# A change to a kernel

A Trainium2 kernel in raw Bass. Each change is traced through the code before it is run; then its result is given, and at the end why.

## The inputs

From the reference program:

~~~python
kernel_name = 'mk_adj_resnorm_d2_adj_r2_ad8b26'
_drawn_inputs = setup_inputs
def setup_inputs(seed: int=0):
    np.random.seed(seed)
    _w = jnp.asarray
    def _rec_inputs():
        import jax
        import jax.numpy as jnp
        _gk = jax.random.key(seed)
        x = -9.806e-05 + 1 * jax.random.normal(jax.random.fold_in(_gk, 1), (4096, 64), jnp.float32)
        _a = jax.random.bernoulli(jax.random.fold_in(_gk, 2), 0.000976562, (4096, 4096))
        _a = jnp.logical_or(_a, jnp.swapaxes(_a, -1, -2))
        _a = jnp.logical_or(_a, jnp.eye(4096, dtype=bool))
        adj = _a.astype(jnp.int32)
        return (x, adj)
    x, adj = _rec_inputs()
    def _L0_gnn_setup():
        import jax, jax.numpy as jnp
        import numpy as np
        ALPHA = 0.2
        NEG_BIG = -9000000000000000.0
        key = jax.random.key(seed)
        k1, k2, k3, k4, k5 = jax.random.split(key, 5)
        N, M, F_in, F_out = (4096, 4096, 64, 64)
        item_embs = jax.random.normal(k1, (N, F_in), dtype=jnp.float32)
        entity_embs = jax.random.normal(k2, (M, F_in), dtype=jnp.float32)
        adj = jax.random.randint(k3, (N, M), 0, 2, dtype=jnp.int32)
        W = jax.random.normal(k4, (F_in, F_out), dtype=jnp.float32)
        a = jax.random.normal(k5, (2 * F_out, 1), dtype=jnp.float32)
        return {'item_embs': item_embs, 'entity_embs': entity_embs, 'adj': adj, 'W': W, 'a': a}
    _L0_gnn_all = _L0_gnn_setup()
    _L0_gnn_in = {k: v for k, v in _L0_gnn_all.items() if k in ('entity_embs', 'W', 'a')}
    del _L0_gnn_all
    def _L1_gnn_setup():
        import jax, jax.numpy as jnp
        import numpy as np
        N = 6144
        IN_C = 64
        OUT_C = 64
        NEG_INF = -1000000000.0
        key = jax.random.key(seed)
        k1, k2, k3, k4 = jax.random.split(key, 4)
        x = jax.random.normal(k1, (N, IN_C), dtype=jnp.float32)
        edge_index = jax.random.randint(k2, (N, N), 0, 2, dtype=jnp.int32)
        weight_w = jax.random.normal(k3, (IN_C, OUT_C), dtype=jnp.float32) * (1.0 / np.sqrt(IN_C))
        weight_a = jax.random.normal(k4, (2 * OUT_C, 1), dtype=jnp.float32) * (1.0 / np.sqrt(OUT_C))
        bias = jnp.zeros((OUT_C,), dtype=jnp.float32)
        return {'x': x, 'edge_index': edge_index, 'weight_w': weight_w, 'weight_a': weight_a, 'bias': bias}
    _L1_gnn_all = _L1_gnn_setup()
    _L1_gnn_in = {k: v for k, v in _L1_gnn_all.items() if k in ('weight_w', 'weight_a', 'bias')}
    del _L1_gnn_all
    return {'x': x, 'adj': adj, 'L0_gnn_entity_embs': _L0_gnn_in['entity_embs'], 'L0_gnn_W': _L0_gnn_in['W'], 'L0_gnn_a': _L0_gnn_in['a'], 'L1_gnn_weight_w': _L1_gnn_in['weight_w'], 'L1_gnn_weight_a': _L1_gnn_in['weight_a'], 'L1_gnn_bias': _L1_gnn_in['bias']}
def setup_inputs(seed=0):
    import zlib
    import numpy as np
    out = dict(_drawn_inputs(seed))
    spreads = {'L1_gnn_bias': (0.0, 0.1)}
    factors = {}
    for name, (base, spread) in spreads.items():
        noise = np.random.default_rng([zlib.crc32(name.encode()), seed]).standard_normal(out[name].shape)
        drawn = base * np.exp(spread * noise) if base else spread * noise
        out[name] = jnp.asarray(drawn.astype(out[name].dtype))
    for name, factor in factors.items():
        out[name] = (out[name] * factor).astype(out[name].dtype)
    return out
~~~

## The kernel

This version passes the check below. Parts that the changes do not touch are left out, as marked.

~~~python
from contextlib import ExitStack
import concourse.bass as bass
from concourse import mybir
F32 = mybir.dt.float32
BF16 = mybir.dt.bfloat16
FP8 = mybir.dt.float8e4
I8 = mybir.dt.int8
I32 = mybir.dt.int32
ALU = mybir.AluOpType
ACT = mybir.ActivationFunctionType
AX = mybir.AxisListType
P = 128
ALPHAS = (0.2, 0.01)
LN_EPS = 1e-5
ONE_AS_INT8, HALF_AS_INT8 = 56.0, 48.0
MASK_MARGIN = 60.0
WIDTHS = ((4, 8, 8, 8, 4), (4, 8, 8, 8, 4))
SEEDS = ((29, 28, 28, 26, 24), (20, 20, 20, 10, 0))
def build(nc, x, adj, E, W0, a0, W1, a1, bias, out):
    N, F = x.shape
    F1 = F + 1
    G = 32
    JT = N // P
    chunks = [(l, sum(w[:c]), w[c]) for l, w in enumerate(WIDTHS) for c in range(len(w))]
    NCH = len(chunks)
    NC = len(WIDTHS[0])
    assert all(sum(w) == JT for w in WIDTHS)
    RT = max(max(w) for w in WIDTHS)
    CW = RT * P
    HALF = N // 2
    Q = 4
    QW = N // 2
    BY_ACT = (slice(0, 4), slice(4, 12, 2), slice(20, 28, 4))
    ACT_TILES = {rt for tiles in BY_ACT for rt in range(JT)[tiles]}
    AHEAD = 2 * (WIDTHS[0][0] + 1)
    SEED_AHEAD, NARROW_SEED_AHEAD = 2, 5
    LAG, NARROW_LAG = 2, 4
    SETUP_AT = 2
    SECOND_S_AT = 16
    SAVE_ACC, PROJECT, SAVE_O, TOTALS_W = 1, 3, 4, 5
    AFTER_WIDE = dict(reciprocal=7, elu=10, sums=13, squares=17, scores=22, rows=25)
    IN_LAST = dict(add_up=6, elu=8, normalise=10, scores=15, rows=22)
    IN_FIRST = dict(reciprocal=6, elu=8, sums=10, squares=14, scores=19, rows=22, maxima=23, second=25)
    IN_LAYER_1 = dict(reciprocal=7, sums=13, squares=18)
    BEHIND_FIRST = 2
    BEFORE_LAST = (19, 20, 21, 22, 23, 26, 27, 28)
    EARLY = (3, 4, 5, 7, 11, 12, 13, 17)
    LATE_AT = 24
    GT = 4
    PB = 3
    ZB = 3
    AB = 3
    BANK = 512
    FIRSTS = (0, NC)
    LAST = NCH - 1
    BY_VECTOR = (NC - 2, LAST)
    KNOWN = JT - WIDTHS[0][-1]
    PART = WIDTHS[1][0]
    assert 2 * PART <= RT and PART // 2 * P <= 512 and max(w[0] for w in WIDTHS[1:]) == PART
    SPREAD = (NC - 2, NC - 1)
    u_scr = nc.dram_tensor("u_row_scratch", [N], BF16, kind="Internal").ap()
    s_scr = nc.dram_tensor("S_rows_scratch", [2, N], F32, kind="Internal").ap()
    with ExitStack() as ctx:
        def sb(name, shape, dt=F32):
            return ctx.enter_context(nc.sbuf_tensor(name, shape, dt))
        def sem(name):
            return ctx.enter_context(nc.semaphore(name))
# ... lines 68 to 73 left out
        PH = CW // 2 + 1
        Pm = sb("Pm", [P, 2 * PB * PH])
        VE = sb("VE", [P, JT, F])
        X = sb("X", [P, JT, F1])
        junk = sb("junk", [P, 2, QW], I8)
        D = sb("D", [P, 2, RT, P], BF16)
        identf = sb("identf", [P, P])
# ... lines 81 to 87 left out
        wbc = sb("wbc", [P, 4, F])
# ... lines 89 to 121 left out
        tanh_bias = sb("tanh_bias", [P, 1])
        acol = sb("acol", [F, 4])
        prod = Pm[:, 0:JT * F].rearrange("p (n f) -> p n f", f=F)
        spare = Pm[:, 2 * PB * PH - HALF:].bitcast(I32)
        landing_in = [H % (AB + 1) if H < 2 * WIDTHS[0][0] else (H - 2 * WIDTHS[0][0]) % AB for H in range(2 * JT)]
        def landing(H):
            return spare if landing_in[H] == AB else adj_in[:, landing_in[H], :]
        def half_before(H):
            return max((h for h in range(H) if landing_in[h] == landing_in[H]), default=-1)
        def landed(H):
            return 16 * sum(landing_in[h] == landing_in[H] for h in range(H + 1))
        columns_of_ones = Pm[:, :].rearrange("p (h c) -> p h c", c=PH)[:, :, PH - 1:PH]
        xprod = S_row[:, :, :].rearrange("p a b -> p (a b)").rearrange("p (n f) -> p n f", f=F)
        arep = tB[0:F, :, :].rearrange("p a b -> p (a b)").rearrange("p (k m) -> p k m", m=P)
        wraw = o[0:F, 0:2, 0:F]
        wT = tA[0:F, 0:2, 0:F]
        wsq = tB[:, 0:2, :]
        SUMS = PART // 2 * P + 1
        assert all(w[0] == PART and 2 * w[0] <= RT for w in WIDTHS)
        totrep = tAB[F:2 * F, RT * (F1 + F) - 2 * P:]
        zps = ctx.enter_context(nc.psum_tensor("zps", [P, ZB, CW], F32))
        acc = ctx.enter_context(nc.psum_tensor("acc", [P, 2, BANK], F32))
        w_loaded, e_loaded, x_loaded = sem("w_loaded"), sem("e_loaded"), sem("x_loaded")
        adj_landed = [sem(f"adj_landed{b}") for b in range(AB + 1)]
        S_landed = [sem("S_landed0"), sem("S_landed1")]
        u_landed = [sem(f"u_landed{c}") for c in range(NC)]
        scr_written, out_written = sem("scr_written"), sem("out_written")
        memsets, ident_done, bias_set = sem("memsets"), sem("ident_done"), sem("bias_set")
        arep_done, wT_turned, wT_saved = sem("arep_done"), sem("wT_turned"), sem("wT_saved")
        wbc_done, wbc_saved, pick_done = sem("wbc_done"), sem("wbc_saved"), sem("pick_done")
        W1p_loaded, W1p_done = sem("W1p_loaded"), sem("W1p_done")
        S_first_written, xprod_done = sem("S_first_written"), sem("xprod_done")
        S_first_landed = [sem("S_first_landed0"), sem("S_first_landed1")]
        udiag_done, uspread_done, u_saved = (
            sem(n) for n in ("udiag_done", "uspread_done", "u_saved"))
        uT_ready, uT_turned, uT_saved = (
            sem(n) for n in ("uT_ready", "uT_turned", "uT_saved"))
        ext_done, ext_turned, ext_diag_done, ext_spread, ebias_done = (
            sem(n) for n in ("ext_done", "ext_turned", "ext_diag_done", "ext_spread", "ebias_done"))
        uS_ready, uS_turned, rows_saved = sem("uS_ready"), sem("uS_turned"), sem("rows_saved")
        ones_set, totrep_saved = sem("ones_set"), sem("totrep_saved")
        totW_done, totW_saved = sem("totW_done"), sem("totW_saved")
        norm2_done, bound_done = sem("norm2_done"), sem("bound_done")
        parts_done, weights_done = sem("parts_done"), sem("weights_done")
        tanh_done, compared, max_done, D_ready = sem("tanh_done"), sem("compared"), sem("max_done"), sem("D_ready")
        turned, z_done, exp_done, pv_done = sem("turned"), sem("z_done"), sem("exp_done"), sem("pv_done")
        seed_done = sem("seed_done")
        acc_saved, proj_done, o_saved = sem("acc_saved"), sem("proj_done"), sem("o_saved")
        flag_added, rden_done, elu_in = sem("flag_added"), sem("rden_done"), sem("elu_in")
        negative_done, elu_done = sem("negative_done"), sem("elu_done")
        y_done, mean_done, sq_done, var_done = sem("y_done"), sem("mean_done"), sem("sq_done"), sem("var_done")
        rstd_done, new_done = sem("rstd_done"), sem("new_done")
        sprod_done, tprod_done = sem("sprod_done"), sem("tprod_done")
        dve_chain, pool_chain = sem("dve_chain"), sem("pool_chain")
        block = ctx.enter_context(nc.Block())
        def layer(C):
            return chunks[C][0]
        def at(what, C):
            table = IN_FIRST if C == NC else IN_LAYER_1 if layer(C) else IN_LAST if C == NC - 1 else AFTER_WIDE
            return table.get(what)
        def R(C):
            return chunks[C][2]
        def xcols(C):
            return slice(chunks[C][1], chunks[C][1] + chunks[C][2])
        def rows(C):
            return slice(chunks[C][1] * P, (chunks[C][1] + chunks[C][2]) * P)
        def written(event):
            return 32 * min(event, SPREAD[0]) + 16 * max(event - SPREAD[0], 0)
        def segments(C):
            third, first_spread = rows(2).start, rows(SPREAD[0]).start
            if C == NC:
                ends = [0, third, first_spread, KNOWN * P, N]
            elif C == NC + 1:
                ends = [0, third, KNOWN * P, N]
            else:
                ends = [0, QW, N]
            return [slice(a, b) for a, b in zip(ends, ends[1:])]
# ... lines 199 to 209 left out
        def narrow(C):
            return R(C) * P <= BANK
        def one_bank(user):
            return user[0] == "step" and narrow(user[1] // JT)
# ... lines 214 to 224 left out
        def buf(what, number):
            return place[what, number] // 2
        def mask_of(k):
            b = place["step", k]
            return zps[:, b // 2, b % 2 * BANK:b % 2 * BANK + R(k // JT) * P]
        def wait_buf(eng, what, number):
            for before, m in users_before[what, number]:
                eng.wait_ge({"step": exp_done, "sums": o_saved, "rows": rows_saved,
                             "totals W": totW_saved, "u": u_saved}[before],
                            {"rows": m + 2, "u": JT // GT + m - SPREAD[0] + 1}.get(before, m + 1))
# ... lines 235 to 245 left out
        def Pm_of(k, first, cols):
            return Pm[:, Pm_at[k] + first:Pm_at[k] + first + cols]
# ... lines 248 to 254 left out
        def seed_ahead(C):
            return NARROW_SEED_AHEAD if narrow(C) else SEED_AHEAD
        seeds_at, seeds_from = {}, 0
        for k in sorted(seeded_steps):
            C, J = k // JT, k % JT
# ... lines 260 to 262 left out
        def seeded(k):
            return k in seeded_steps
        def seeds(k):
            return sum(seeded(i) for i in range(k))
        def wait_v(eng, H):
            by_act = sum(h // 2 in ACT_TILES for h in range(H + 1))
            if H // 2 in ACT_TILES:
                eng.wait_ge(tanh_done, by_act)
            else:
                eng.wait_ge(compared, H + 1 - by_act)
        def wait_S(eng, C):
            if C < 2:
                eng.wait_ge(S_first_landed[C], 16)
            else:
                eng.wait_ge(S_landed[C % 2], 16 * (C // 2))
        def group_tiles(C):
            return 2 if R(C) > 4 else 1
        def diagonals_of(C):
            return C + 1 + (C > NC)
        def flags_of(C):
            return C + 1 + (C >= NC)
        def u_bank(g):
            return zps[:, g // 2 % ZB, g % 2 * BANK:(g % 2 + 1) * BANK]
        def stored(C):
            return 16 * (C - NC + 1)
        def halves_at(C, J):
            if C + 1 >= NC:
                return []
            first, end = max(AHEAD, 2 * chunks[C + 1][1]), 2 * (chunks[C + 1][1] + R(C + 1))
            return [h for h in range(first, end) if (h - first) * halves_within(C) // (end - first) == J]
        def halves_within(C):
            return 20 if C == NC - 2 else 27
# ... lines 295 to 315 left out
        EXT_T, EXT_S = (0, slice(0, 2)), (1, slice(2, 3))
        def ext_places(event):
            n, cols = event
            w = cols.stop - cols.start
            return w, acc[0:w, 0, 0:P], acc[:, 0, 2 * P + 4 * n:2 * P + 4 * n + w]
        def chain(eng, sem_, count):
            def link(ins):
                count[0] += 1
                ins.then_inc(sem_, 1)
                eng.wait_ge(sem_, count[0])
            return link
        @block.sync
        def _(sp):
            def load_half(H):
                if half_before(H) >= 0:
                    wait_v(sp, half_before(H))
                elif landing_in[H] == AB:
                    sp.wait_ge(ext_done, 1)
                sp.dma_start(landing(H), adj[H // 2 * P:(H // 2 + 1) * P, H % 2 * HALF:(H % 2 + 1) * HALF])\
                    .then_inc(adj_landed[landing_in[H]], 16)
            def load_S(C):
                if C >= 2:
                    sp.wait_ge(z_done, JT * (C - 1) - seeds(JT * (C - 1)))
                    sp.wait_ge(seed_done, seeds(JT * (C - 1)))
                if layer(C):
                    sp.wait_ge(scr_written, written(C - NC + 1))
                sp.dma_start(S_row[:, C % 2, 0:R(C) * P], s_scr[layer(C):layer(C) + 1, rows(C)]
                             .broadcast_to([P, R(C) * P])).then_inc(S_landed[C % 2], 16)
            def store_rows(C):
                sp.wait_ge(rows_saved, C + 2)
                if C not in SPREAD:
                    sp.dma_start(u_scr[rows(C)].rearrange("(n m) -> n m", m=P), rowsU[0:R(C), :])\
                        .then_inc(scr_written, 16)
                sp.dma_start(s_scr[1, rows(C)].rearrange("(n m) -> n m", m=P), rowsS[0:R(C), :])\
                    .then_inc(scr_written, 16)
            def load_u(C):
                wait_v(sp, 2 * JT - 3)
                sp.wait_ge(scr_written, written(max(C + 1, 2)))
                sp.dma_start(u_row[1][:, rows(C)], u_scr[rows(C)].rearrange("(one n) -> one n", one=1)
                             .broadcast_to([P, R(C) * P])).then_inc(u_landed[C], 16)
            def store_out(C):
                sp.wait_ge(new_done, C + 1)
                sp.dma_start(out[rows(C), :].rearrange("(r p) f -> p r f", p=P), tB[:, 0:R(C), :])\
                    .then_inc(out_written, 16)
            sp.dma_start(VE[:, :, :], E.rearrange("(n p) f -> p n f", p=P)).then_inc(e_loaded, 16)
            sp.dma_start(X[:, :, 0:F], x.rearrange("(n p) f -> p n f", p=P)).then_inc(x_loaded, 16)
            for H in range(AHEAD):
                load_half(H)
            for C in range(NCH):
                for J in range(JT):
                    for H in halves_at(C, J):
                        load_half(H)
                    if C == 0 and J == SECOND_S_AT:
                        sp.wait_ge(S_first_written, 16)
                        sp.dma_start(S_row[:, 1, 0:R(1) * P], s_scr[0:1, rows(1)].broadcast_to([P, R(1) * P]))\
                            .then_inc(S_first_landed[1], 16)
                if C == NC - 2:
# ... lines 373 to 388 left out
            store_out(LAST)
            sp.wait_ge(out_written, stored(LAST))
        def tiles_of(C):
            n = R(C)
            return X[:, xcols(C), 0:F], o[:, 0:n, 0:F], tA[:, 0:n, 0:F], tB[:, 0:n, :]
        def per_row(t, C):
            return t[:, 0:R(C)].unsqueeze(2).broadcast_to([P, R(C), F])
        def per_feature(t, C):
            return t.unsqueeze(1).broadcast_to([P, R(C), F])
        def add_up(eng, ns, link, C):
            n = R(C)
# ... lines 400 to 416 left out
            if C == 0:
                eng.wait_ge(x_loaded, 16)
            ns.tensor_tensor(tBf, h, xs, ALU.add).then_inc((elu_in, y_done)[layer(C)], 1)
        def normalise(eng, ns, link, C, sums, squares):
# ... lines 421 to 434 left out
        def scale(eng, ns, C):
            xs, h, tAf, tBf = tiles_of(C)
            eng.wait_ge(rstd_done, C + 1)
            ns.tensor_tensor((xs, tBf)[layer(C)], tBf, per_row(rstd, C), ALU.mult).then_inc(new_done, 1)
        def reciprocal(C):
            nc.vector.wait_ge(flag_added, C + 1)
            nc.vector.reciprocal(rden[:, 0:R(C)], o[:, 0:R(C), F]).then_inc(rden_done, 1)
        @block.gpsimd
        def _(pool):
            link = chain(pool, pool_chain, [0])
            g = nc.gpsimd
            g.memset(identf[:, :], 0.0).then_inc(ident_done, 1)
            g.memset(W1p[:, :], 0.0).then_inc(memsets, 1)
            g.memset(totW[:, F:F1], float(N)).then_inc(memsets, 1)
            g.memset(ones[:, :], 1.0).then_inc(memsets, 1)
            g.memset(onesb[:, :], 1.0).then_inc(memsets, 1)
            link(g.memset(u_unit[:, :], 1.0 / HALF_AS_INT8))
            link(g.memset(g_unit[:, :], 1.0 / 0.5))
            for tiles in BY_ACT:
                g.memset(u_unit[:, tiles], 1.0 / ONE_AS_INT8).then_inc(memsets, 1)
                g.memset(g_unit[:, tiles], 1.0).then_inc(memsets, 1)
            g.memset(mhalf[:, :], -0.5).then_inc(memsets, 1)
            g.memset(X[:, :, F:F1], 1.0).then_inc(memsets, 1)
            pool.wait_ge(ident_done, 1)
            g.affine_select(out=identf[:, :], in_=identf[:, :], compare_op=ALU.not_equal, fill=1.0,
                            base=0, pattern=[[-1, P]], channel_multiplier=1).then_inc(ident_done, 1)
            def inverse(C):
                pool.wait_ge(var_done, C + 1)
                g.tensor_tensor(rstd[:, 0:R(C)], var[:, 0:R(C)], mhalf[:, 0:R(C)], ALU.pow).then_inc(rstd_done, 1)
            pool.wait_ge(wbc_saved, 1)
            pool.wait_ge(x_loaded, 16)
            g.tensor_tensor(xprod, X[:, :, 0:F], wbc[:, 0, :].unsqueeze(1).broadcast_to([P, JT, F]), ALU.mult)\
                .then_inc(xprod_done, 1)
            pool.wait_ge(rows_saved, 1)
            pool.dma_start(s_scr[0, :].rearrange("(n m) -> n m", m=P), rowsS[:, :]).then_inc(S_first_written, 16)
            pool.wait_ge(S_first_written, 16)
            pool.dma_start(S_row[:, 0, 0:R(0) * P], s_scr[0:1, rows(0)].broadcast_to([P, R(0) * P]))\
                .then_inc(S_first_landed[0], 16)
            pool.wait_ge(memsets, 5)
            pool.wait_ge(W1p_loaded, 80)
            for half in range(2):
                at, cols = slice(half * F, half * F + F - 1), slice(half * F1, half * F1 + F)
                link(g.tensor_tensor(W1p[at, cols], W1p[at, cols], W1_first[at, :], ALU.subtract))
            for half in range(2):
                g.tensor_copy(W1p[:, half * F1 + F:(half + 1) * F1], identf[:, (half + 1) * F - 1:(half + 1) * F])\
                    .then_inc(W1p_done, 1)
            pool.wait_ge(norm2_done, 1)
            link(g.tensor_tensor(norm_inv[:, :], norm2[:, :], mhalf[:, 0:2], ALU.pow))
            g.tensor_tensor(bound[:, :], norm2[:, :], norm_inv[:, :], ALU.mult).then_inc(bound_done, 1)
            for C in range(NCH):
                if C == NC - 2:
                    pool.wait_ge(pv_done, JT * C + JT)
                    g.memset(columns_of_ones, 1.0).then_inc(ones_set, 1)
                if C in BY_VECTOR:
                    inverse(C)
                    continue
                add_up(pool, g, link, C)
                normalise(pool, g, link, C, None, None)
                inverse(C)
                scale(pool, g, C)
                if layer(C) == 0 and C not in SPREAD:
                    xs, h, tAf, tBf = tiles_of(C)
                    pool.wait_ge(new_done, C + 1)
                    g.tensor_tensor(tAf, xs, per_feature(wbc[:, 2, :], C), ALU.mult).then_inc(sprod_done, 1)
                    g.tensor_tensor(tBf, xs, per_feature(wbc[:, 3, :], C), ALU.mult).then_inc(tprod_done, 1)
        @block.scalar
        def _(act):
            a = nc.scalar
            for l, (W, weights) in enumerate(((W0, a0), (W1, a1))):
                act.dma_start(wraw[:, l, :], W).then_inc(w_loaded, 16)
                for k in range(2):
                    act.dma_start(acol[:, 2 * l + k:2 * l + k + 1], weights[k * F:(k + 1) * F, :])\
                        .then_inc(w_loaded, 16)
            act.wait_ge(memsets, 1)
            for half in range(2):
                act.dma_start(W1p[half * F:half * F + F - 1, half * F1:half * F1 + F], W1[1:F, :])\
                    .then_inc(W1p_loaded, 16)
                act.dma_start(W1p[half * F + F - 1:half * F + F, half * F1:half * F1 + F],
                              bias.rearrange("(one f) -> one f", one=1)).then_inc(W1p_loaded, 16)
            act.dma_start(W1_first[:, :], W1[0:1, :].broadcast_to([P, F])).then_inc(W1p_loaded, 16)
            def convert(H):
                act.wait_ge(adj_landed[landing_in[H]], landed(H))
                a.activation(v[:, H // 2, H % 2 * HALF:(H % 2 + 1) * HALF], landing(H), ACT.Tanh,
                             bias=tanh_bias[:, :], scale=40.0, saturate=False).then_inc(tanh_done, 1)
            def save_rows(C):
                act.wait_ge(uS_turned, C + 2)
                if C:
                    act.wait_ge(scr_written, written(C))
                else:
                    act.wait_ge(S_first_written, 16)
                if C not in SPREAD:
                    a.activation(rowsU[0:R(C), :], zps[0:R(C), buf("rows", C), 0:P], ACT.Copy)
                a.activation(rowsS[0:R(C), :], zps[0:R(C), buf("rows", C), BANK:BANK + P], ACT.Copy)\
                    .then_inc(rows_saved, 1)
            def save_u(g, sl):
                act.wait_ge(uspread_done, g + 1)
                a.activation(u_row[0][:, sl], u_bank(g)[:, 0:sl.stop - sl.start], ACT.Copy).then_inc(u_saved, 1)
            def save_spread_u(C):
                act.wait_ge(uspread_done, JT // GT + C - SPREAD[0] + 1)
                wait_v(act, 2 * JT - 3)
                a.activation(u_row[1][:, rows(C)], zps[:, buf("u", C), 0:R(C) * P], ACT.Copy).then_inc(u_saved, 1)
            def weigh_parts():
                act.wait_ge(parts_done, 1)
                a.activation(part_weight[:, :], part_weight[:, :], ACT.Exp).then_inc(weights_done, 1)
            def save_totals(l):
                act.wait_ge(acc_saved, FIRSTS[l] + 1)
                for part in range(1 + l):
                    last = a.activation(totrep[:, part * P:(part + 1) * P],
                                        tAB[F:2 * F, (part + 1) * SUMS - 1:(part + 1) * SUMS].broadcast_to([F, P]),
                                        ACT.Copy)
                last.then_inc(totrep_saved, 1)
            def save_totals_W(l):
                act.wait_ge(totW_done, l + 1)
                if l:
                    act.wait_ge(flag_added, NC)
                a.activation(totW[:, 0:F], zps[:, buf("totals W", l), 0:F], ACT.Copy)\
                    .then_inc(totW_saved, 1)
# ... lines 552 to 570 left out
            def save_o(C):
# ... lines 572 to 575 left out
                groups = R(C) // n
                z = zps[:, buf("sums", C), :]
                if C == NC:
                    for s in range(2):
# ... lines 580 to 594 left out
                a.activation(o[:, 0:R(C), F].rearrange("p (q r) -> p r q", r=n),
                             z[:, BANK:BANK + 4 * n].rearrange("p (r q) -> p r q", q=4)[:, :, 0:groups],
                             ACT.Copy).then_inc(o_saved, 1)
            def elu_exp(C):
                act.wait_ge(elu_in, C + 1)
                a.activation(tA[:, 0:R(C), 0:F], tB[:, 0:R(C), :], ACT.Relu, scale=-1.0).then_inc(negative_done, 1)
                act.wait_ge(negative_done, C + 1)
                a.activation(o[:, 0:R(C), 0:F], tA[:, 0:R(C), 0:F], ACT.Exp, scale=-1.0).then_inc(elu_done, 1)
            act.wait_ge(bias_set, 1)
            for H in range(SETUP_AT):
                convert(H)
            for g in range(JT // GT):
                save_u(g, slice(g * GT * P, (g + 1) * GT * P))
            for H in range(SETUP_AT, AHEAD):
                convert(H)
            for C in range(NCH):
                act.wait_ge(ebias_done, 3 + 3 * (C >= NC) + 3 * (C > NC))
                wait_S(act, C)
                for J in range(JT):
                    k = JT * C + J
                    if C:
                        if J == SAVE_ACC:
                            save_acc(C - 1)
                        if J == SAVE_O:
                            save_o(C - 1)
# ... lines 620 to 647 left out
                                 bias=ebias[:, layer(C), int(seeded(k)), J:J + 1])\
                        .then_inc(exp_done, 1)
            save_acc(LAST)
            save_o(LAST)
        @block.vector
        def _(dve):
            link = chain(dve, dve_chain, [0])
            d = nc.vector
            d.memset(tanh_bias[:, :], -20.0).then_inc(bias_set, 1)
            dve.wait_ge(w_loaded, 96)
            for k in range(4):
                ins = d.tensor_copy(arep[:, k, :], acol[:, k:k + 1].broadcast_to([F, P]))
                ins.then_inc(arep_done, 1)
            dve.wait_ge(ident_done, 2)
            link(d.tensor_copy(identb[:, :], identf[:, :]))
            for q in range(4):
                last = d.tensor_copy(pick[:, q:q + 1], identf[:, q * G:q * G + 1])
            last.then_inc(pick_done, 1)
            dve.wait_ge(wT_turned, 1)
            d.tensor_copy(wT, zps[0:F, 0:2, 0:F]).then_inc(wT_saved, 1)
            dve.wait_ge(wbc_done, 1)
            d.tensor_copy(wbc[:, :, :], zps[:, 1, BANK:BANK + 4 * F].rearrange("p (k f) -> p k f", f=F))\
                .then_inc(wbc_saved, 1)
            dve.wait_ge(wbc_saved, 1)
            dve.wait_ge(e_loaded, 16)
            link(d.tensor_tensor(prod, VE[:, :, :], wbc[:, 1, :].unsqueeze(1).broadcast_to([P, JT, F]), ALU.mult))
            link(d.tensor_reduce(t_col[:, :], prod, AX.X, ALU.add))
            def ext_out(event):
                n, cols = event
                if cols.start == 0:
                    link(d.tensor_reduce(ext[:, 0:1], t_col[:, :], AX.X, ALU.max))
                    link(d.tensor_reduce(ext[:, 1:2], t_col[:, :], AX.X, ALU.min))
                if cols.stop == 3:
                    link(d.tensor_reduce(ext[:, 2:3], s_col[:, :], AX.X, ALU.min))
                negated = slice(max(cols.start, 1), cols.stop)
                d.tensor_scalar(ext[:, negated], ext[:, negated], -1.0, None, ALU.mult).then_inc(ext_done, 1)
            def ext_max(event):
                n, cols = event
                w, turned_ext, spread = ext_places(event)
                dve.wait_ge(ext_turned, n + 1)
                link(d.tensor_reduce(ext_row[0:w, :], turned_ext, AX.X, ALU.max))
                d.tensor_scalar(ext_diag[0:w, 0:w], identf[0:w, 0:w], ext_row[0:w, 0:1], None, ALU.mult)\
                    .then_inc(ext_diag_done, 1)
            def ext_in(event):
                n, cols = event
                w, turned_ext, spread = ext_places(event)
                dve.wait_ge(ext_spread, n + 1)
                link(d.tensor_copy(g3[:, cols], spread))
            def t_scalars(l, g):
                link(d.tensor_scalar(tmin[:, l:l + 1], g[1], -1.0, None, ALU.mult))
                link(d.tensor_tensor(halfR[:, l:l + 1], g[0], g[1], ALU.add))
                link(d.tensor_scalar(halfR[:, l:l + 1], halfR[:, l:l + 1], 0.5, MASK_MARGIN, ALU.mult, ALU.add))
            def s_scalars(l, g):
                al = ALPHAS[l]
                link(d.tensor_scalar(Alo1[:, :], g[2], -(1.0 - al), None, ALU.mult))
                link(d.scalar_tensor_tensor(Alo2[:, :], g[0], -al, Alo1[:, :], ALU.mult, ALU.add))
                link(d.scalar_tensor_tensor(Alo[:, :], g[0], -1.0, Alo2[:, :], ALU.mult, ALU.min))
                link(d.tensor_tensor(K[:, l:l + 1], Alo[:, :], halfR[:, l:l + 1], ALU.subtract))
            def t_columns(l, cols):
                al = ALPHAS[l]
                link(d.tensor_scalar(tau_col[:, l, cols], t_col[:, cols], 1.0 - al, None, ALU.mult))
                d.tensor_scalar(ntau_col[:, l, cols], t_col[:, cols], al - 1.0, None, ALU.mult).then_inc(ebias_done, 1)
            def s_columns(l, cols):
                al = ALPHAS[l]
                link(d.tensor_scalar(S_col[:, l, cols], s_col[:, cols], -(1.0 - al), None, ALU.mult))
                d.tensor_scalar(ebias[:, l, 0, cols], t_col[:, cols], al, K[:, l:l + 1], ALU.mult, ALU.add)\
                    .then_inc(ebias_done, 1)
                d.tensor_scalar(ebias[:, l, 1, cols], t_col[:, cols], K[:, l:l + 1], None, ALU.add)\
                    .then_inc(ebias_done, 1)
            def norms():
                link(d.tensor_tensor(wsq, wbc[:, 2:4, :], wbc[:, 2:4, :], ALU.mult))
                link(d.tensor_reduce(norm2[:, :], wsq, AX.X, ALU.add))
                d.tensor_scalar(norm2[:, :], norm2[:, :], 1.01 * F, 1.0, ALU.mult, ALU.add).then_inc(norm2_done, 1)
            def bounds():
                dve.wait_ge(bound_done, 1)
                g = bound[:, 1:2], bound[:, 1:2], bound[:, 0:1]
                link(d.tensor_scalar(uoff[:, 1:2], bound[:, 1:2], 1.0, None, ALU.add))
                t_scalars(1, g)
                s_scalars(1, g)
            def compare(H):
                dve.wait_ge(adj_landed[landing_in[H]], landed(H))
                d.tensor_scalar(v[:, H // 2, H % 2 * HALF:(H % 2 + 1) * HALF], landing(H), 0.0, 0.5,
                                ALU.is_gt, ALU.subtract, saturate=False).then_inc(compared, 1)
            maxima = [0]
            def row_max(C, r, q):
                at = maxima[0]
                maxima[0] += 1
                rt = chunks[C][1] + r
                cols = segments(C)[q]
                if layer(C) == 0:
                    wait_v(dve, 2 * rt + q)
                if C == 0:
                    dve.wait_ge(u_saved, (q + 1) * QW // (GT * P))
                if C in (NC, NC + 1):
                    for c in range(NC):
                        if cols.start < rows(c).stop and rows(c).start < cols.stop:
                            if c in SPREAD:
                                dve.wait_ge(u_saved, JT // GT + c - SPREAD[0] + 1)
                            else:
                                dve.wait_ge(u_landed[c], 16)
                if at >= 2:
                    dve.wait_ge(max_done, at - 1)
                d.tensor_tensor_reduce(out=junk[:, at % 2, 0:cols.stop - cols.start],
                                       in0=v_bytes[:, rt, cols], in1=u_row[layer(C)][:, cols], scale=1.0, scalar=-3.0e38,
                                       op0=ALU.mult, op1=ALU.max, accum_out=um[:, C % 3, r, q:q + 1])\
                    .then_inc(max_done, 1)
            def row_terms(C, qs):
                l, xc, n = layer(C), xcols(C), R(C)
                al = ALPHAS[l]
                um8_, T_, a_, A_, g_ = (b[:, 0:n] for b in (um8, T8, a8, A8, g8))
                dve.wait_ge(max_done, maxima[0])
                link(d.tensor_reduce(um8_, um[:, C % 3, 0:n, qs], AX.X, ALU.max))
                link(d.tensor_tensor(T_, um8_, u_unit[:, xc], ALU.mult))
                link(d.tensor_scalar(T_, T_, uoff[:, l:l + 1], tmin[:, l:l + 1], ALU.subtract, ALU.max))
                link(d.scalar_tensor_tensor(a_, T_, -al, S_col[:, l, xc], ALU.mult, ALU.subtract))
                link(d.scalar_tensor_tensor(A_, T_, -1.0, a_, ALU.mult, ALU.min))
                link(d.scalar_tensor_tensor(g_, A_, K[:, l:l + 1], g_unit[:, xc], ALU.subtract, ALU.mult))
            def write_diagonals(C, first):
                for r in range(R(C)):
                    last = d.tensor_scalar(D[:, C % 2, first + r, :], identb[:, :], g8[:, r:r + 1], None, ALU.mult)
                last.then_inc(D_ready, 1)
            def write_flags(C, um8_):
                if C >= 2:
                    dve.wait_ge(flag_added, C - 1)
                link(d.tensor_scalar(flag[:, C % 2, 0:R(C)], um8_, 0.0, 1.0, ALU.is_lt, ALU.mult))
            def diagonals(C):
                row_terms(C, slice(0, len(segments(C)) - (C == NC)))
                if C >= 2:
                    dve.wait_ge(turned, JT * (C - 1))
                if C - 2 in SPREAD:
                    dve.wait_ge(uspread_done, JT // GT + C - 2 - SPREAD[0] + 1)
                if C == NC:
                    link(d.tensor_copy(um_known[:, :], um8[:, 0:PART]))
                    d.tensor_copy(g_parts[:, 0, :], g8[:, 0:PART])
                else:
                    write_flags(C, um8[:, 0:R(C)])
                write_diagonals(C, 0)
            def second_diagonals():
                row_terms(NC, slice(len(segments(NC)) - 1, len(segments(NC))))
                write_diagonals(NC, PART)
                link(d.tensor_copy(g_parts[:, 1, :], g8[:, 0:PART]))
                link(d.tensor_tensor(um_known[:, :], um_known[:, :], um8[:, 0:PART], ALU.max))
                write_flags(NC, um_known[:, :])
                link(d.tensor_tensor(g_least[:, :], g_parts[:, 0, :], g_parts[:, 1, :], ALU.min))
                for part in range(2):
                    last = d.tensor_tensor(part_weight[:, part * PART:(part + 1) * PART], g_least[:, :],
                                           g_parts[:, part, :], ALU.subtract)
                last.then_inc(parts_done, 1)
            def u_diagonals(C):
                n = R(C)
                dve.wait_ge(turned, JT * (C + 1))
                dve.wait_ge(uS_ready, C + 2)
                d.tensor_tensor(D[:, C % 2, 0:n, :], identb[:, :].unsqueeze(1).broadcast_to([P, n, P]),
                                uS[:, 0, 0:n].unsqueeze(2).broadcast_to([P, n, P]), ALU.mult).then_inc(udiag_done, 1)
            def sums(C):
                dve.wait_ge(y_done, C + 1)
                link(d.tensor_reduce(tot1[:, 0:R(C)], tB[:, 0:R(C), :], AX.X, ALU.add))
                d.tensor_scalar(mean[:, 0:R(C)], tot1[:, 0:R(C)], -1.0 / F, None, ALU.mult).then_inc(mean_done, 1)
            def squares(C):
                dve.wait_ge(sq_done, C + 1)
                link(d.tensor_reduce(tot2[:, 0:R(C)], tA[:, 0:R(C), 0:F], AX.X, ALU.add))
                d.tensor_scalar(var[:, 0:R(C)], tot2[:, 0:R(C)], 1.0 / F, LN_EPS, ALU.mult, ALU.add)\
                    .then_inc(var_done, 1)
            def scores(C):
                xc = xcols(C)
                if C in SPREAD:
# ... lines 814 to 816 left out
                    dve.wait_ge(new_done, C + 1)
                    d.tensor_tensor(tAf, xs, per_feature(wbc[:, 2, :], C), ALU.mult).then_inc(sprod_done, 1)
                    d.tensor_tensor(tBf, xs, per_feature(wbc[:, 3, :], C), ALU.mult).then_inc(tprod_done, 1)
                dve.wait_ge(sprod_done, C + 1)
                link(d.tensor_reduce(s_col[:, xc], tA[:, 0:R(C), 0:F], AX.X, ALU.add))
# ... lines 822 to 842 left out
            for n in range(2 * R(0)):
                if n == 1:
                    dve.wait_ge(uS_turned, 1)
                    d.tensor_copy(rowsS[:, :], acc[0:JT, 1, 0:P]).then_inc(rows_saved, 1)
                    ext_max(EXT_S)
                if n == 2:
                    ext_in(EXT_S)
                    s_scalars(0, extremes)
                    s_columns(0, slice(0, JT))
                row_max(0, n // 2, n % 2)
            d.memset(columns_of_ones, 1.0).then_inc(ones_set, 1)
            diagonals(0)
            for C in range(NCH):
                wait_S(dve, C)
                nxt = C + 1
                for J in range(JT):
                    k = JT * C + J
                    if C:
                        if J == at("add_up", C):
# ... lines 862 to 892 left out
                        row_max(*piece)
                    if J == JT - 2 and nxt < NCH:
                        diagonals(nxt)
            add_up(dve, d, link, LAST)
            normalise(dve, d, link, LAST, sums, squares)
            scale(dve, d, LAST)
        @block.tensor
        def _(pe):
            t = nc.tensor
            pe.wait_ge(w_loaded, 96)
            pe.wait_ge(ident_done, 2)
            for l in range(2):
                last = t.transpose(zps[0:F, l, 0:F], wraw[:, l, :], identf[0:F, 0:F])
            last.then_inc(wT_turned, 1)
            pe.wait_ge(arep_done, 4)
            pe.wait_ge(wT_saved, 1)
            for k in range(4):
                last = t.matmul(zps[:, 1, BANK + k * F:BANK + (k + 1) * F], arep[:, k, :], wT[:, k // 2, :],
                                start=True, stop=True)
            last.then_inc(wbc_done, 1)
            def turn_rows(C):
                pe.wait_ge(uS_ready, C + 2)
                wait_buf(pe, "rows", C)
                z, n = buf("rows", C), R(C)
                if C not in SPREAD:
                    t.transpose(zps[0:n, z, 0:P], uS[:, 0, 0:n], identf[:, :])
                t.transpose(zps[0:n, z, BANK:BANK + P], uS[:, 1, 0:n], identf[:, :]).then_inc(uS_turned, 1)
            def spread_u_rows(g):
                if g >= 2 * ZB:
                    pe.wait_ge(u_saved, g - 2 * ZB + 1)
                for i in range(GT):
                    n = g * GT + i
                    last = t.matmul(u_bank(g)[:, i * P:(i + 1) * P], identb[0:JT, n:n + 1].broadcast_to([JT, P]),
                                    rowsU[:, :], start=i == 0, stop=True, skip_group_check=True)
                last.then_inc(uspread_done, 1)
            def spread_u(C):
                pe.wait_ge(udiag_done, C - SPREAD[0] + 1)
                wait_buf(pe, "u", C)
                for r in range(0, R(C), GT):
                    last = t.matmul(zps[:, buf("u", C), r * P:(r + GT) * P], onesb[:, :],
                                    D[:, C % 2, r:r + GT, :].rearrange("p n m -> p (n m)"), start=True, stop=True)
                last.then_inc(uspread_done, 1)
            def turn_ext(event):
                n, cols = event
                w, turned_ext, spread = ext_places(event)
                pe.wait_ge(ext_done, n + 1)
                t.transpose(turned_ext, ext[:, cols], identf[:, :]).then_inc(ext_turned, 1)
            def spread_ext(event):
                n, cols = event
                w, turned_ext, spread = ext_places(event)
                pe.wait_ge(ext_diag_done, n + 1)
                t.matmul(spread, ones[0:w, 0:1].broadcast_to([w, P]), ext_diag[0:w, 0:w], start=True, stop=True)\
                    .then_inc(ext_spread, 1)
            def totals_W(l):
                pe.wait_ge(totrep_saved, l + 1)
                wait_buf(pe, "totals W", l)
                if l:
                    pe.wait_ge(W1p_done, 2)
                for part in range(1 + l):
                    last = t.matmul(zps[:, buf("totals W", l), 0:F], totrep[:, part * P:(part + 1) * P],
                                    (identf[F:2 * F, F:2 * F], W1p[F:2 * F, F1:F1 + F])[l],
                                    start=part == 0, stop=part == l)
                last.then_inc(totW_done, 1)
# ... lines 956 to 976 left out
            def product(k):
                C, J = k // JT, k % JT
# ... lines 979 to 1002 left out
            def last_product(C, J, of):
                if narrow(C) and of == C:
                    return JT * C + J - (NARROW_LAG if J % 2 else JT)
                return JT * C + J - LAG
# ... lines 1007 to 1009 left out
            pe.wait_ge(uT_ready, 1)
            t.transpose(acc[0:JT, 1, 3 * P:4 * P], uS[:, 0, 0:JT], identf[:, :]).then_inc(uT_turned, 1)
            pe.wait_ge(uT_saved, 1)
            pe.wait_ge(wbc_saved, 1)
            for g in range(JT // GT):
                spread_u_rows(g)
            pe.wait_ge(uS_ready, 1)
            t.transpose(acc[0:JT, 1, 0:P], uS[:, 1, 0:JT], identf[:, :]).then_inc(uS_turned, 1)
            turn_ext(EXT_S)
            spread_ext(EXT_S)
            pe.wait_ge(pick_done, 1)
            pe.wait_ge(u_saved, JT // GT)
            next_product = 0
            for C in range(NCH):
                pe.wait_ge(D_ready, diagonals_of(C))
                for J in range(JT):
                    k = JT * C + J
                    if C - 1 in FIRSTS and J == TOTALS_W:
                        totals_W(layer(C))
                    if C:
                        if J == PROJECT:
                            project(C - 1)
# ... lines 1032 to 1043 left out
                    for r in range(R(C)):
                        last = t.matmul(mask[:, r * P:(r + 1) * P],
                                        v[:, chunks[C][1] + r, J * P:(J + 1) * P], D[:, C % 2, PART * second + r, :],
                                        start=(r * P % BANK == 0 and not seeded(k)), stop=True,
                                        skip_group_check=True)
                    last.then_inc(turned, 1)
                    while next_product <= last_product(C, J, next_product // JT):
# ... lines 1051 to 1055 left out
_INS = ["x", "adj", "L0_gnn_entity_embs", "L0_gnn_W", "L0_gnn_a", "L1_gnn_weight_w", "L1_gnn_weight_a", "L1_gnn_bias"]
def kernel(**inputs):
# ... lines 1058 to 1062 left out
    for name in _INS:
        a = _np.ascontiguousarray(inputs[name])
        arrays[f"in_{name}"] = a
        args.append(nc.dram_tensor(f"in_{name}", a.shape, mybir.dt.from_np(a.dtype), kind="ExternalInput").ap())
    out = nc.dram_tensor("out", inputs["x"].shape, F32, kind="ExternalOutput").ap()
# ... lines 1068 to 1071 left out
~~~

## The check

Each version is built for the chip and then run in the instruction-level simulator with its race detector on. The run must end, and the outputs must be finite and agree with the reference within bounds. A version can fail by a data race, a semaphore race, a deadlock, NaN or inf, wrong values, a read of memory that it has not written, or a refusal by the build. The simulator fills memory that was never written with NaN and refuses most reads of bytes that still belong to an earlier tile.

## Change 1, to the kernel above

~~~diff
--- before.py
+++ after.py
@@ -141,7 +141,8 @@
         totrep = tAB[F:2 * F, RT * (F1 + F) - 2 * P:]
         zps = ctx.enter_context(nc.psum_tensor("zps", [P, ZB, CW], F32))
         acc = ctx.enter_context(nc.psum_tensor("acc", [P, 2, BANK], F32))
-        w_loaded, e_loaded, x_loaded = sem("w_loaded"), sem("e_loaded"), sem("x_loaded")
+        w_loaded = [sem("w_loaded0"), sem("w_loaded1")]
+        e_loaded, x_loaded = sem("e_loaded"), sem("x_loaded")
         adj_landed = [sem(f"adj_landed{b}") for b in range(AB + 1)]
         S_landed = [sem("S_landed0"), sem("S_landed1")]
         u_landed = [sem(f"u_landed{c}") for c in range(NC)]
@@ -357,6 +358,7 @@
                 sp.wait_ge(new_done, C + 1)
                 sp.dma_start(out[rows(C), :].rearrange("(r p) f -> p r f", p=P), tB[:, 0:R(C), :])\
                     .then_inc(out_written, 16)
+            sp.dma_start(wraw[:, 0, :], W0).then_inc(w_loaded[0], 16)
             sp.dma_start(VE[:, :, :], E.rearrange("(n p) f -> p n f", p=P)).then_inc(e_loaded, 16)
             sp.dma_start(X[:, :, 0:F], x.rearrange("(n p) f -> p n f", p=P)).then_inc(x_loaded, 16)
             for H in range(AHEAD):
@@ -500,11 +502,11 @@
         @block.scalar
         def _(act):
             a = nc.scalar
-            for l, (W, weights) in enumerate(((W0, a0), (W1, a1))):
-                act.dma_start(wraw[:, l, :], W).then_inc(w_loaded, 16)
-                for k in range(2):
-                    act.dma_start(acol[:, 2 * l + k:2 * l + k + 1], weights[k * F:(k + 1) * F, :])\
-                        .then_inc(w_loaded, 16)
+            for k in range(2):
+                act.dma_start(acol[:, k:k + 1], a0[k * F:(k + 1) * F, :]).then_inc(w_loaded[0], 16)
+            act.dma_start(wraw[:, 1, :], W1).then_inc(w_loaded[1], 16)
+            for k in range(2):
+                act.dma_start(acol[:, 2 + k:3 + k], a1[k * F:(k + 1) * F, :]).then_inc(w_loaded[1], 16)
             act.wait_ge(memsets, 1)
             for half in range(2):
                 act.dma_start(W1p[half * F:half * F + F - 1, half * F1:half * F1 + F], W1[1:F, :])\
@@ -654,20 +656,25 @@
             link = chain(dve, dve_chain, [0])
             d = nc.vector
             d.memset(tanh_bias[:, :], -20.0).then_inc(bias_set, 1)
-            dve.wait_ge(w_loaded, 96)
-            for k in range(4):
-                ins = d.tensor_copy(arep[:, k, :], acol[:, k:k + 1].broadcast_to([F, P]))
-                ins.then_inc(arep_done, 1)
+            def repeat_weights(l):
+                dve.wait_ge(w_loaded[l], 48)
+                for k in range(2 * l, 2 * l + 2):
+                    d.tensor_copy(arep[:, k, :], acol[:, k:k + 1].broadcast_to([F, P])).then_inc(arep_done, 1)
+            def save_turned_W(l):
+                dve.wait_ge(wT_turned, l + 1)
+                d.tensor_copy(wT[:, l, :], zps[0:F, l, 0:F]).then_inc(wT_saved, 1)
+            def save_weights(l):
+                dve.wait_ge(wbc_done, l + 1)
+                d.tensor_copy(wbc[:, 2 * l:2 * l + 2, :], zps[:, 1, BANK + 2 * l * F:BANK + (2 * l + 2) * F]
+                              .rearrange("p (k f) -> p k f", f=F)).then_inc(wbc_saved, 1)
+            repeat_weights(0)
             dve.wait_ge(ident_done, 2)
             link(d.tensor_copy(identb[:, :], identf[:, :]))
             for q in range(4):
                 last = d.tensor_copy(pick[:, q:q + 1], identf[:, q * G:q * G + 1])
             last.then_inc(pick_done, 1)
-            dve.wait_ge(wT_turned, 1)
-            d.tensor_copy(wT, zps[0:F, 0:2, 0:F]).then_inc(wT_saved, 1)
-            dve.wait_ge(wbc_done, 1)
-            d.tensor_copy(wbc[:, :, :], zps[:, 1, BANK:BANK + 4 * F].rearrange("p (k f) -> p k f", f=F))\
-                .then_inc(wbc_saved, 1)
+            save_turned_W(0)
+            save_weights(0)
             dve.wait_ge(wbc_saved, 1)
             dve.wait_ge(e_loaded, 16)
             link(d.tensor_tensor(prod, VE[:, :, :], wbc[:, 1, :].unsqueeze(1).broadcast_to([P, JT, F]), ALU.mult))
@@ -715,6 +722,7 @@
                 d.tensor_scalar(ebias[:, l, 1, cols], t_col[:, cols], K[:, l:l + 1], None, ALU.add)\
                     .then_inc(ebias_done, 1)
             def norms():
+                dve.wait_ge(wbc_saved, 2)
                 link(d.tensor_tensor(wsq, wbc[:, 2:4, :], wbc[:, 2:4, :], ALU.mult))
                 link(d.tensor_reduce(norm2[:, :], wsq, AX.X, ALU.add))
                 d.tensor_scalar(norm2[:, :], norm2[:, :], 1.01 * F, 1.0, ALU.mult, ALU.add).then_inc(norm2_done, 1)
@@ -849,6 +857,12 @@
                     ext_in(EXT_S)
                     s_scalars(0, extremes)
                     s_columns(0, slice(0, JT))
+                if n == 3:
+                    repeat_weights(1)
+                if n == 4:
+                    save_turned_W(1)
+                if n == 5:
+                    save_weights(1)
                 row_max(0, n // 2, n % 2)
             d.memset(columns_of_ones, 1.0).then_inc(ones_set, 1)
             diagonals(0)
@@ -899,17 +913,17 @@
         @block.tensor
         def _(pe):
             t = nc.tensor
-            pe.wait_ge(w_loaded, 96)
+            def spread_weights(l):
+                pe.wait_ge(w_loaded[l], 48)
+                t.transpose(zps[0:F, l, 0:F], wraw[:, l, :], identf[0:F, 0:F]).then_inc(wT_turned, 1)
+                pe.wait_ge(arep_done, 2 * l + 2)
+                pe.wait_ge(wT_saved, l + 1)
+                for k in range(2 * l, 2 * l + 2):
+                    last = t.matmul(zps[:, 1, BANK + k * F:BANK + (k + 1) * F], arep[:, k, :], wT[:, l, :],
+                                    start=True, stop=True)
+                last.then_inc(wbc_done, 1)
             pe.wait_ge(ident_done, 2)
-            for l in range(2):
-                last = t.transpose(zps[0:F, l, 0:F], wraw[:, l, :], identf[0:F, 0:F])
-            last.then_inc(wT_turned, 1)
-            pe.wait_ge(arep_done, 4)
-            pe.wait_ge(wT_saved, 1)
-            for k in range(4):
-                last = t.matmul(zps[:, 1, BANK + k * F:BANK + (k + 1) * F], arep[:, k, :], wT[:, k // 2, :],
-                                start=True, stop=True)
-            last.then_inc(wbc_done, 1)
+            spread_weights(0)
             def turn_rows(C):
                 pe.wait_ge(uS_ready, C + 2)
                 wait_buf(pe, "rows", C)
@@ -1019,6 +1033,8 @@
             spread_ext(EXT_S)
             pe.wait_ge(pick_done, 1)
             pe.wait_ge(u_saved, JT // GT)
+            spread_weights(1)
+            pe.wait_ge(wbc_saved, 2)
             next_product = 0
             for C in range(NCH):
                 pe.wait_ge(D_ready, diagonals_of(C))
~~~

### Trace

1. The hunks in order.
- `w_loaded` becomes a list of two semaphores.
- SP gains the load of `W0` into `wraw[:, 0, :]`, ahead of `E`, `x` and adjacency loads.
- ACT loads both columns of `a0`, then `W1`, then both columns of `a1`.
- Vector's setup is split by layer into `repeat_weights`, `save_turned_W` and `save_weights`. These touch `arep`, `wT`, `wbc` and `zps[:, 0..1]`.
- `norms` gains `dve.wait_ge(wbc_saved, 2)`.
- The first row-maxima loop gains three calls, at `n == 3, 4, 5`.
- TensorE's setup becomes `spread_weights(l)`: layer 0 at the start, layer 1 after `u_saved` reaches 8, followed by a wait for `wbc_saved` 2.

2. Can a count of 48 be met by the wrong transfers? `w_loaded[0]` receives 16 from SP for `W0` and 16 from each of the two `a0` loads on ACT. The total is 48, and every increment is needed. `w_loaded[1]` receives 16 for `W1` and 32 for the two `a1` loads, again exactly 48. The Trainium skill's DMA page says that partial counts do not show which bytes have landed. Here `dve.wait_ge(w_loaded[l], 48)` and `pe.wait_ge(w_loaded[l], 48)` ask for the whole sum, so the mix of two queues does no harm.

3. The column slices: layer 0 fills `acol[:, 0:1]` and `acol[:, 1:2]`. Layer 1 fills `acol[:, 2:3]` and `acol[:, 3:4]`. `repeat_weights(0)` reads k = 0, 1 and `repeat_weights(1)` reads k = 2, 3. Each read names a column whose load its own semaphore counts.

4. Layer 0 on TensorE and Vector. TensorE waits `ident_done` 2 and `w_loaded[0]` 48, then transposes `wraw[:, 0, :]` into `zps[0:F, 0, 0:F]`, raising `wT_turned` to 1. Vector has raised `arep_done` to 2, passes `ident_done` 2 (from gpsimd), writes `identb` and `pick`, and copies `wT[:, 0, :]`, raising `wT_saved` to 1. TensorE passes `arep_done` 2 and `wT_saved` 1, writes columns 512 to 639 of `zps[:, 1]`, and raises `wbc_done` to 1. Vector copies these to `wbc[:, 0:2, :]`; `wbc_saved` is 1. No wait of this chain needs a later instruction of the same engine.

5. Do early readers of `wbc` need planes 2 and 3? Gpsimd's `xprod` waits `wbc_saved` 1 and reads `wbc[:, 0, :]`. Vector's `prod` waits the same and reads `wbc[:, 1, :]`. Both planes are in the first copy. Planes 2 and 3 are read by `norms`, by the gpsimd products for layer 0 output, and by `scores`. Those products wait for `new_done`, which comes after products on TensorE; TensorE enters its main loop only after `pe.wait_ge(wbc_saved, 2)`.

6. Layer 1 on TensorE: are its PSUM banks free? `zps` has 1024 fp32 columns per slot, thus two banks. `spread_weights(1)` writes `zps[0:F, 1, 0:F]`, bank 2 of `zps`, and columns 640 to 767 of slot 1, bank 3. `u_bank(g)` is slot `g // 2 % 3`, half `g % 2`: g = 0 to 5 use banks 0 to 5, and g = 6, 7 return to banks 0 and 1. Banks 2 and 3 therefore last held g = 2, 3. ACT drains them in `save_u`, and `pe.wait_ge(u_saved, JT // GT)` asks for all 8 before the new call. No ACT read remains there to collide with the TensorE write.

7. Does the second pair of `start=True` matmuls destroy anything still needed in bank 3? Planes 0 and 1 were copied before `wbc_saved` 1, which TensorE waited for ahead of `spread_u_rows`. The PSUM page says that `first_mm` clears bits, not data, over the bank. Column groups k = 2 and k = 3 are disjoint and each is a single matmul without accumulation, so the second clear loses no sum.

8. Vector reads of those banks: `save_turned_W(1)` waits `wT_turned` 2, and TensorE then waits `wT_saved` 2 before it writes bank 3. `save_weights(1)` waits `wbc_done` 2. TensorE next waits `wbc_saved` 2 before any seed or mask of the main loop. Vector's bank 2 and bank 3 reads are thus ordered against the writes on both sides.

9. Can the interleaved calls deadlock? `R(0)` is 4, so `n` runs 0 to 7 and 3, 4, 5 are all reached. At n = 0, `row_max` waits `u_saved` 4; at n = 1 it waits 8. ACT gets these from `save_u` after only `convert(0)` and `convert(1)`, and TensorE issues all eight spreads first. At n = 1 Vector needs `uS_turned` 1, and `ext_max(EXT_S)` needs `ext_turned` 2; TensorE issues both before layer 1. `spread_ext(EXT_S)` needs `ext_diag_done` 2, given at n = 1, and Vector receives `ext_spread` 2 at n = 2. TensorE can then enter `spread_weights(1)` while Vector reaches n = 3.

10. At n = 3 Vector raises `arep_done` to 4 after `w_loaded[1]` 48, whose loads ACT issued at its start. At n = 4 it waits `wT_turned` 2: TensorE needs only `w_loaded[1]` and earlier values. At n = 5 it waits `wbc_done` 2, which needs `arep_done` 4 and `wT_saved` 2, both already issued. `diagonals(0)` comes afterwards, so TensorE's wait for `wbc_saved` 2 precedes `D_ready` 1 without a cycle.

11. Do the aliases outlive the longer setup? `wraw` lies in `o`, `wT` in `tA`, `arep` in `tB`. The `save_o` body is partly left out, but its first call is `save_o(0)` in C = 1, after TensorE's work of C = 0. `add_up` on `tB` and `tA` starts after that too. `xprod` lies in `S_row`, `prod` in `Pm`; neither overlaps. The later `arep` writes cover k = 2, 3 only, columns 256 to 511 of `tB`'s 512.

12. `wsq` is `tB[:, 0:2, :]`, columns 0 to 127, which is `arep[:, 0, :]` on the lower partitions. TensorE's last read of that plane ended before `wbc_done` 1, and Vector waited for it.

13. Where is `norms()` called? Its call is in left-out lines. A call ahead of n = 5 would wait on Vector for an increment that Vector itself issues later, and would hang. The printed lines do not place it there. Its consumer on gpsimd, `pool.wait_ge(norm2_done, 1)`, stands after the first `S` load is issued and before `add_up`, so a call in the main loop would serve it. From the main loop the wait passes at once, since the n loop has finished. It also orders the `wbc` copy against the same-engine read, which the Vector page asks for.

14. New operands: fp32 copies from PSUM to SBUF on Vector with one PSUM input, 64-partition transposes, and matmul operands starting at partition 0 as earlier. All shapes agree: `wT[:, l, :]` is [64, 64] and the second `wbc` slice is [128, 2, 64]. The other setup waits keep their partners.

15. The riskiest new access is the late reuse of banks 2 and 3 of `zps`, closed by `u_saved` 8 before and `wbc_saved` 2 after. The unseen place of `norms()` remains the main doubt, as a hang. The printed code supports a forecast that the version passes.

Verdict before the run: it passes the check (chance of passing: 84 in 100).

### Result

The version failed with a data race.

~~~text
PsumBankConflict: PSUM bank conflict (core 0): Activation WRITE(zps) and the earlier PE WRITE(zps) both use PSUM bank 2, partitions 0-31, and nothing orders them: the earlier instruction is PE instruction #42 and engine Activation is only synchronized with PE instructions through #41.
Prior Instruction I-3459 :  PE Matmult wait:S[w_loaded1]>=48 out=[dt.float32@zps_set+1024:[[3072, 64], [1, 64]]] in=[dt.float32@identf_set:[[128, 64], [1, 64]], dt.float32@o_set+65:[[520, 64], [1, 64]]] start_tensor_calc=True stop_tensor_calc=True is_transpose=True tile_size=(64, 64) tile_position=(0, 0)  update:S[wT_turned]++1
Current Instruction I-540 : ACT Activation out=[dt.float32@zps_set+1024:[[3072, 128], [1, 512]]] in=[dt.float32@S_row_set:[[2048, 128], [1, 512]], dt.float32@ntau_col_set+2:[[64, 128], [1, 1]], 1, 0] func=ActivationFunctionType.Relu  update:S[seed_done]++1
~~~

## Trying a fix

The message sets a seed by ACT (I-540, 512 columns of bank 2, step 2 by `ntau_col_set+2`) against the transpose of `wraw[:, 1, :]` (I-3459, PE #42). ACT passes `ebias_done` 3, raised at `n == 2`, and seeds unhindered; only TensorE waits for `wbc_saved` 2. The late `spread_weights(1)` set it off. A wait on ACT alone would uncover wrong sums: seeded masks use `start=False` and need written-bits that `spread_u_rows` left set over 512 columns. The transpose and both matmuls with `start=True` clear bits in banks 2 and 3, so masks would overwrite seeds. Layer 1 can instead use PSUM outside `zps`. `acc[:, 1]` serves: Vector's `rowsS` copy precedes `ext_diag_done` 2, and TensorE waits for `wbc_saved` 2 before products.

~~~diff
--- before.py
+++ after.py
@@ -315,4 +315,6 @@
             n = 2 * R(nxt)
             return [(nxt, i // 2, i % 2) for i in range(n) if i * 29 // n + 1 == J]
+        W_turned_at = (zps[0:F, 0, 0:F], acc[0:F, 1, 0:F])
+        W_spread_at = (zps[:, 1, BANK:BANK + 2 * F], acc[:, 1, P:P + 2 * F])
         EXT_T, EXT_S = (0, slice(0, 2)), (1, slice(2, 3))
         def ext_places(event):
@@ -663,8 +665,8 @@
             def save_turned_W(l):
                 dve.wait_ge(wT_turned, l + 1)
-                d.tensor_copy(wT[:, l, :], zps[0:F, l, 0:F]).then_inc(wT_saved, 1)
+                d.tensor_copy(wT[:, l, :], W_turned_at[l]).then_inc(wT_saved, 1)
             def save_weights(l):
                 dve.wait_ge(wbc_done, l + 1)
-                d.tensor_copy(wbc[:, 2 * l:2 * l + 2, :], zps[:, 1, BANK + 2 * l * F:BANK + (2 * l + 2) * F]
+                d.tensor_copy(wbc[:, 2 * l:2 * l + 2, :], W_spread_at[l]
                               .rearrange("p (k f) -> p k f", f=F)).then_inc(wbc_saved, 1)
             repeat_weights(0)
@@ -916,9 +918,9 @@
             def spread_weights(l):
                 pe.wait_ge(w_loaded[l], 48)
-                t.transpose(zps[0:F, l, 0:F], wraw[:, l, :], identf[0:F, 0:F]).then_inc(wT_turned, 1)
+                t.transpose(W_turned_at[l], wraw[:, l, :], identf[0:F, 0:F]).then_inc(wT_turned, 1)
                 pe.wait_ge(arep_done, 2 * l + 2)
                 pe.wait_ge(wT_saved, l + 1)
                 for k in range(2 * l, 2 * l + 2):
-                    last = t.matmul(zps[:, 1, BANK + k * F:BANK + (k + 1) * F], arep[:, k, :], wT[:, l, :],
+                    last = t.matmul(W_spread_at[l][:, k % 2 * F:(k % 2 + 1) * F], arep[:, k, :], wT[:, l, :],
                                     start=True, stop=True)
                 last.then_inc(wbc_done, 1)
~~~

Layer 1 no longer touches `zps`, so early seeds meet neither its writes nor cleared bits. Its transpose uses columns 0 to 63 of `acc[:, 1]`, its products columns 128 to 255; Vector's earlier reads there are ordered through `ext_diag_done`, and ACT's first printed use of `acc` is `save_acc(0)`. No semaphore count or allocation changes. The remaining risk is a left-out use of `acc` or a hidden fault around `norms()`; its wait cannot hang from the main loop. Chance of passing: 86 in 100.

The patched version passed the check.

The run confirms that moving layer 1's setup into `acc[:, 1]` cures the race and keeps it late; the patched version was not run on a chip. It adds no wait. One claim of the try needs correcting. "only TensorE waits for `wbc_saved` 2": Vector's `norms` does too. Another, "would uncover wrong sums", is not proved: no printed run shows a lost seed, and that part rests on left-out lines.

## Why change 1 failed

The rule that decides the case: two engines may not access one PSUM bank and quadrant unless something orders them. The message applies it, and the PSUM page says that a chip raises `PSUM_COLLISION` when two such accesses meet in time; a transpose landing late would also overwrite seed data. Before the change both transposes preceded the `u` spreads, so ACT's waits on `uspread_done` in `save_u` put every seed after them.

The trace in hindsight. Step 6 went wrong by omission: "No ACT read remains there to collide with the TensorE write" is true of reads, but the step took ACT only as a reader draining `u`, never as a writer of the next contents. Step 8 repeated this with "ordered against the writes on both sides", which holds for Vector and TensorE alone. Its "before any seed or mask of the main loop" holds for masks only, since a seed is an ACT instruction that TensorE's wait does not hold back. Step 15 called the reuse of banks 2 and 3 "closed" and was false for the same reason.

The printed code pointed to another writer: masks use `start=(r * P % BANK == 0 and not seeded(k))`, `NARROW_SEED_AHEAD` lets the seeds of a narrow chunk such as C = 0 run ahead, and ACT's loop opens on `ebias_done` and `wait_S`, neither of which follows `spread_weights(1)`. Step 9 even placed `ext_spread` 2 before Vector reached n = 3.

Step 7 was too narrow as well. It asked only whether a clear loses a sum of the setup, while cleared bits also matter to a later seeded mask without `start`. Whether a seed would be lost that way depends on left-out lines; the patched version takes the question away, since layer 1's setup no longer clears bits in `zps`.

To carry over. When setup work on shared PSUM is moved later, list every engine that next reads or writes those banks, not only those that last read them, and trace a wait ahead of each such access back to the moved instruction.
